# A change to a kernel

A Trainium2 kernel in raw Bass. Each change is traced through the code before it is run; then its result is given, and at the end why.

## The inputs

The reference program's inputs, by name, type and shape:

~~~text
L0_attn_x: float32 [8, 256, 128]
L0_attn_Wq: float32 [128, 128]
L0_attn_bq: float32 [128]
L0_attn_Wkd: float32 [128, 64]
L0_attn_bkd: float32 [64]
L0_attn_Wku: float32 [32, 256]
L0_attn_bku: float32 [256]
L0_attn_Wo: float32 [128, 128]
L0_attn_bo: float32 [128]
L0_ffn_shared_w1: float32 [512, 128]
L0_ffn_shared_b1: float32 [512]
L0_ffn_shared_w2: float32 [128, 512]
L0_ffn_shared_b2: float32 [128]
L0_ffn_router_w: float32 [8, 128]
L0_ffn_router_b: float32 [8]
L0_ffn_spec_w1: float32 [8, 512, 128]
L0_ffn_spec_b1: float32 [8, 512]
L0_ffn_spec_w2: float32 [8, 128, 512]
L0_ffn_spec_b2: float32 [8, 128]
L0_c: float32 [8, 128]
L0_wmod: float32 [128, 768]
L1_attn_alpha: float32 [1, 1, 128]
L1_attn_fc_w: float32 [128, 128]
L1_attn_fc_b: float32 [128]
L1_attn_fc_r_w: float32 [128, 128]
L1_attn_fc_r_b: float32 [128]
L1_attn_fc_i_w: float32 [128, 128]
L1_attn_fc_i_b: float32 [128]
L1_attn_fc_gate_w: float32 [128, 128]
L1_attn_fc_gate_b: float32 [128]
L1_attn_norm_w: float32 [128]
L1_attn_norm2_w: float32 [128]
L1_attn_mlp_gate_w: float32 [384, 128]
L1_attn_mlp_gate_b: float32 [384]
L1_attn_mlp_fc_w: float32 [384, 128]
L1_attn_mlp_fc_b: float32 [384]
L1_attn_out_w: float32 [128, 384]
L1_attn_out_b: float32 [128]
L1_ffn_Wg: float32 [128, 8]
L1_ffn_W1: float32 [8, 128, 256]
L1_ffn_W3: float32 [8, 128, 256]
L1_ffn_W2: float32 [8, 256, 128]
L1_c: float32 [8, 128]
L1_wmod: float32 [128, 768]
~~~

## The kernel

This version passes the check below. Parts that the changes do not touch are left out, as marked.

~~~python
import concourse.bass as bass
from concourse import mybir
from contextlib import ExitStack
TOK, D, BATCHES, SEQ = 2048, 128, 8, 256
BLK, NBLK = 512, 4
HEADS, HD, GROUPS = 16, 8, 4
UNITS = BATCHES * GROUPS
E0, F0 = 9, 512
# ... lines 9 to 15 stand in the diff
    at, out = 0, {}
    for name, width in widths.items():
        out[name] = at
        at += width
    return out, at
VAT, VN = columns(VECS)
MAT_AT, MN = columns(MATS)
def build(nc, xT, wmod, vecs, mats, kmats, rows, b2, w0, w1, comb0, comb1, outT):
    f32, r32, bf16 = mybir.dt.float32, mybir.dt.float32r, mybir.dt.bfloat16
    ALU, ACT, AX = mybir.AluOpType, mybir.ActivationFunctionType, mybir.AxisListType
    ctx = ExitStack()
    with ctx:
        def sb(name, shape, dt=f32):
            return ctx.enter_context(nc.sbuf_tensor(name, shape, dt))
        def sem(name):
            return ctx.enter_context(nc.semaphore(name))
        def f(ap):
            return ap.bitcast(f32)
        def blk(tile, t, n=BLK):
            return tile[:, t * n:(t + 1) * n]
        X = sb("X", [128, TOK])
        HN = sb("HN", [128, TOK])
        HH = sb("HH", [128, TOK], r32)
        HL = sb("HL", [128, TOK], r32)
        XC = sb("XC", [128, TOK])
        STAT = sb("STAT", [128, TOK])
        AR = sb("AR", [128, 17408])
        RA = sb("RA", [128, 8192], r32)
        WS = sb("WS", [128, 1024])
        WH = sb("WH", [128, 2, 1024], r32)
        WL = sb("WL", [128, 2, 1024], r32)
        V = sb("V", [128, VN])
# ... lines 48 to 54 stand in the diff
        MC = sb("MC", [128, 2, 2, 8])
        GS = sb("GS", [128, 2, 2, 8])
        GA = sb("GA", [128, 2, 2, 8])
        MG = sb("MG", [128, 2, 2, 8])
        BI = sb("BI", [128, 2, 4])
        SC = sb("SC", [128, 16])
        CON = sb("CON", [128, 4])
        OND = sb("OND", [128, 128])
        IDF = sb("IDF", [128, 128])
        IDB = sb("IDB", [128, 128], bf16)
        MQ = sb("MQ", [128, 256])
        MKK = sb("MKK", [128, 128], bf16)
        SP = sb("SP", [128, 4])
        PS = ctx.enter_context(nc.psum_tensor("PS", [128, 8, 512], f32))
        def vec(name, i=0):
            return V[:, VAT[name] + i:VAT[name] + i + 1]
        def mat(name, i=0, n=128):
# ... lines 72 to 78 stand in the diff
        QKX = RA[:, 0:2048].rearrange("p (g k n) -> p g k n", g=4, k=2)
        QX, KX = QKX[:, :, 0, :], QKX[:, :, 1, :]
        QM = RA[:, 2048:2560].rearrange("p (r n) -> p r n", r=2)
# ... lines 82 to 89 stand in the diff
        SU = sb("SU", [128, 2, 256])
        G = AR[:, 0:2048].rearrange("p (c n) -> p c n", c=4)
        SG = AR[:, 2048:3072].rearrange("p (c n) -> p c n", c=2)
        YW = AR[:, 3072:4096].rearrange("p (r n) -> p r n", r=2)
        ACC = AR[:, 4096:6144]
        WB = AR[:, 6144:10240].rearrange("p (r n) -> p r n", r=2)
        CT = AR[:, 10240:12288]
        GH = RA[:, 0:4096].rearrange("p (r c n) -> p r c n", r=2, c=4)
        GL = RA[:, 4096:8192].rearrange("p (r c n) -> p r c n", r=2, c=4)
        R_, I_, GATE, HS, A_, SA = (AR[:, 2048 * i:2048 * (i + 1)] for i in range(6))
        H2 = AR[:, 12288:14336]
        GG = AR[:, 14336:15872].rearrange("p (c n) -> p c n", c=3)
        PF = AR[:, 15872:17408].rearrange("p (c n) -> p c n", c=3)
        RT = {n: AR[:, 12288 + 128 * i:12416 + 128 * i].rearrange("p (i e) -> p i e", e=8)
              for i, n in enumerate(("lg", "e", "k1", "k2", "e2", "w"))}
        RM = {n: sb("RM_" + n, [128, 16]) for n in ("m", "m1", "km1", "m2", "km2", "den")}
        COMB = sb("COMB", [128, 16, E0])
        in_x = [sem(f"in_x{t}") for t in range(NBLK)]
        in_vec, in_mod, in_mats, in_k, in_rows = map(sem, ("in_vec", "in_mod", "in_mats", "in_k", "in_rows"))
        const_done, ident_done, silu_done, mod_psum, mod_done, gate_done, sp_done = map(
            sem, ("const_done", "ident_done", "silu_done", "mod_psum", "mod_done", "gate_done", "sp_done"))
        mean_done, cen_done, sq_done, var_done, lnv_done, rstd_done, nrm_done, hn_done, hh_done, hl_done = map(
            sem, ("mean_done", "cen_done", "sq_done", "var_done", "lnv_done", "rstd_done", "nrm_done",
                  "hn_done", "hh_done", "hl_done"))
        x_upd, y_scaled = sem("x_upd"), sem("y_scaled")
        out_done = sem("out_done")
        kd_done, lat_done, v_psum, vall_done, ones_done = map(
            sem, ("kd_done", "lat_done", "v_psum", "vall_done", "ones_done"))
        (proj_done, qk_evac, qx_ready, s_done, max_done, mp_ready, mt_done, qm_ready, st_done,
         exp_done, pv_done, ot_done, su_done, ls_done, rsx_done, on_done, vx_ready, wo_done) = map(
            sem, ("proj_done", "qk_evac", "qx_ready", "s_done", "max_done", "mp_ready",
                  "mt_done", "qm_ready", "st_done", "exp_done", "pv_done", "ot_done", "su_done",
                  "ls_done", "rsx_done", "on_done", "vx_ready", "wo_done"))
        l1_split = sem("l1_split")
# ... lines 124 to 129 stand in the diff
        ln_done = sem("ln_done")
        mlp_psum, gg_done, pf_done, ph_done, pl_done, z_psum, z_done = map(
            sem, ("mlp_psum", "gg_done", "pf_done", "ph_done", "pl_done", "z_psum", "z_done"))
        def moe_sems(n):
            names = ("logits", "lg", "exps", "rstep", "comb", "combT", "ct", "stored", "b2_psum", "acc_init",
                     "gate_psum", "first_gates", "w_in", "split", "wb_in0", "wb_in1", "h", "act", "prod", "gh", "lo", "y", "ymul", "acc")
            return {k: sem(f"moe{n}_{k}") for k in names}
        moe = [moe_sems(0), moe_sems(1)]
        block = ctx.enter_context(nc.Block())
        def values_of(b0, kt, a, b):
            return VX[:, b0 % 2, kt, :].rearrange("p (h c) -> p h c", c=32)[:, :, a:b]
        def centred(k):
            return {0: 0, 1: 1, 2: 2, 5: 3}[k]
        turns = [(2, 0), (2, 1), (3, 0), (2, 2), (3, 1), (2, 3), (3, 2), (3, 3)]
# ... lines 144 to 157 left out
        def _(sp):
            sp.dma_start(V[:, :], vecs).then_inc(in_vec, 16)
# ... lines 160 to 162 left out
            sp.dma_start(KM[:, :], kmats).then_inc(in_k, 16)
            sp.dma_start(M[:, :], mats).then_inc(in_mats, 16)
            sp.dma_start(ROWS[:, :], rows).then_inc(in_rows, 16)
            sp.dma_start(B2[:, :], b2).then_inc(in_rows, 16)
            for n, (w, comb, ne, width) in enumerate(((w0, comb0, E0, 1024), (w1, comb1, E1, 768))):
                s = moe[n]
                for e in range(2):
                    if e == 1:
                        sp.wait_ge(s["split"], 2)
                    elif n == 1:
                        sp.wait_ge(moe[0]["split"], 2 * E0)
# ... lines 174 to 182 left out
                    sp.wait_ge(s["ymul"], (4 if n == 0 else 8) * (e - 1))
                    sp.dma_start(WB[:, slot, :], comb[bass.ds(e, 1), :].to_broadcast([128, TOK])).then_inc(s[f"wb_in{slot}"], 16)
                with sp.Fori(0, 3) as it:
                    for u in range(2):
                        later(2 * it + 2 + u, u)
                if ne == 9:
                    later(8, 0)
            for t in range(NBLK):
                sp.wait_ge(x_upd, 4 * 3 + t + 1)
                sp.dma_start(blk(outT, t), blk(X, t)).then_inc(out_done, 16)
            sp.wait_ge(out_done, 16 * NBLK)
        @block.gpsimd
        def _(gp):
            gp.memset(CON[:, 0:1], 1e-5).then_inc(const_done, 1)
            gp.memset(CON[:, 1:2], 1e-6).then_inc(const_done, 1)
            gp.memset(CON[:, 2:3], 1.0).then_inc(const_done, 1)
            gp.memset(OND[:, :], 1.0 / D).then_inc(const_done, 1)
            for m in (IDF, IDB, MQ, MKK, MP):
                gp.memset(f(m[:]) if m is MP else m[:], 0.0).then_inc(ident_done, 1)
            gp.wait_ge(ident_done, 5)
            for m in (IDF, IDB):
                gp.affine_select(out=m[:, :], in_=m[:, :], compare_op=ALU.not_equal, fill=1.0, base=0,
                                 pattern=[[-1, 128]], channel_multiplier=1).then_inc(ident_done, 1)
            gp.affine_select(out=MQ[:, 128:256], in_=MQ[:, 128:256], compare_op=ALU.is_ge, fill=MASKED, base=0,
                             pattern=[[-1, 128]], channel_multiplier=1).then_inc(ident_done, 1)
            gp.affine_select(out=MKK[:, :], in_=MKK[:, :], compare_op=ALU.is_ge, fill=MASKED, base=0,
                             pattern=[[1, 128]], channel_multiplier=-1).then_inc(ident_done, 1)
            for b0 in range(2):
                gp.memset(VX[:, b0, :, :], 0.0).then_inc(ones_done, 1)
            gp.wait_ge(ones_done, 2)
# ... lines 213 to 219 stand in the diff
            gp.tensor_tensor(out=LL[:, :], in0=lm, in1=f(LH[:, :]), op=ALU.subtract).then_inc(l1_split, 1)
            def split_weights(n, e, slot, width):
                s = moe[n]
                gp.tensor_scalar(WH[:, slot, 0:width], WS[:, 0:width], 1.0, 0.0, ALU.mult, ALU.add)\
                  .then_inc(s["split"], 1)
                gp.wait_ge(s["split"], 2 * e + 1)
                gp.tensor_tensor(out=WL[:, slot, 0:width], in0=WS[:, 0:width], in1=f(WH[:, slot, 0:width]),
                                 op=ALU.subtract).then_inc(s["split"], 1)
            def split_hidden(k, src, t):
                if k in (3, 4):
                    gp.wait_ge(nrm_done, norm_at(k, t) + 1)
                else:
                    gp.wait_ge(hn_done, 8 * centred(k) + 2 * t + 2)
                gp.tensor_scalar(blk(HH, t), blk(src, t), 1.0, 0.0, ALU.mult, ALU.add).then_inc(hh_done, 1)
            def experts(n, ne, width):
                s = moe[n]
                def acc(m, t, e=None):
# ... lines 237 to 242 left out
                    gp.tensor_tensor(out=blk(ACC, t), in0=blk(ACC, t), in1=YW[:, t % 2, :], op=ALU.add)\
                      .then_inc(s["acc"], 1)
                gp.wait_ge(s["acc_init"], 4)
                for m in range(8):
                    acc(m, m % 4, 2 + m // 4 if m % 4 == 1 else None)
                    if m % 4 == 1:
                        split_weights(n, 2 + m // 4, m // 4, width)
                with gp.Fori(1, 3) as it:
                    for u in range(8):
                        acc(8 * it + u, u % 4, 2 * it + 2 + u // 4 if u % 4 == 1 else None)
                        if u % 4 == 1:
                            split_weights(n, 2 * it + 2 + u // 4, u // 4, width)
                for m in range(24, 32):
                    acc(m, m % 4, 8 if m == 25 and ne == 9 else None)
                    if m == 25 and ne == 9:
                        split_weights(n, 8, 0, width)
            def join(n):
# ... lines 260 to 266 stand in the diff
            for n in range(UNITS):
                if n + 3 < UNITS:
                    join(n + 3)
            gp.wait_ge(moe[0]["w_in"], 16)
            split_weights(0, 0, 0, 1024)
            for t in range(NBLK):
                split_hidden(1, HN, t)
            for c in range(4):
                gp.wait_ge(moe[0]["act"], 2 * (c + 1))
                gp.tensor_tensor(out=GL[:, 0, c, :], in0=G[:, c, :], in1=f(GH[:, 0, c, :]), op=ALU.subtract)\
                  .then_inc(moe[0]["lo"], 1)
            gp.wait_ge(moe[0]["w_in"], 32)
            split_weights(0, 1, 1, 1024)
            experts(0, E0, 1024)
            gp.wait_ge(moe[0]["y"], 4 * E0)
# ... lines 282 to 288 left out
            for t in range(NBLK):
                for c in range(3):
# ... lines 291 to 294 left out
                    gp.tensor_scalar(GH[:, t % 2, c, :], PF[:, c, :], 1.0, 0.0, ALU.mult, ALU.add)\
# ... lines 296 to 299 left out
        def _(act):
# ... lines 301 to 310 left out
            def inverse(k, t):
# ... lines 312 to 314 left out
                act.activation(blk(STAT, t), PS[:, variance_bank(k, t), :], ACT.Ln, bias=eps).then_inc(lnv_done, 1)
                act.wait_ge(lnv_done, at + 1)
                act.activation(blk(STAT, t), blk(STAT, t), ACT.Exp, scale=-0.5).then_inc(rstd_done, 1)
            def norm_stats(k, src):
                act.preload_act_table_set("natural_log_exp_and_others")
                for t in range(NBLK):
                    square(k, src, t)
                    if t > 0:
                        inverse(k, t - 1)
                inverse(k, NBLK - 1)
            def router_exp(n):
                s = moe[n]
                act.wait_ge(s["lg"], 3)
                act.activation(RT["e"][:, :, :], RT["lg"][:, :, :], ACT.Exp).then_inc(s["exps"], 1)
            act.wait_ge(in_vec, 16)
            act.activation(SC[:, :], V[:, VAT["c"]:VAT["c"] + 16], ACT.Silu).then_inc(silu_done, 1)
            norm_stats(0, XC)
            act.activation(SP[:, 0:1], vec("alpha"), ACT.Abs).then_inc(sp_done, 1)
            act.wait_ge(sp_done, 1)
            act.activation(SP[:, 1:2], SP[:, 0:1], ACT.Exp, scale=-1.0).then_inc(sp_done, 1)
            act.wait_ge(sp_done, 2)
            act.wait_ge(const_done, 4)
# ... lines 337 to 355 stand in the diff
                    if n0 >= 2:
                        act.wait_ge(pv_done, n - 1)
                    act.activation(PR[:, n0 % 2, 2 * h:2 * h + 2, :], PS[:, 2 + 2 * h:4 + 2 * h, 0:384],
                                   ACT.Exp, scale=SCALE).then_inc(exp_done, 1)
            def evac_out(n, n0):
                act.wait_ge(pv_done, n + 1)
                if n0 >= 2:
                    act.wait_ge(on_done, n - 1)
                act.activation(OT[:, n0 % 2, :], PS[:, 7, 0:256], ACT.Copy).then_inc(ot_done, 1)
            def recip(n, n0):
                act.wait_ge(su_done, n + 1)
                act.activation(SU[:, n0 % 2, :], SU[:, n0 % 2, :], ACT.Ln).then_inc(ls_done, 1)
                act.wait_ge(ls_done, n + 1)
                act.activation(SU[:, n0 % 2, :], SU[:, n0 % 2, :], ACT.Exp, scale=-1.0).then_inc(rsx_done, 1)
# ... lines 370 to 403 left out
            def gelus(m, m0, e):
                for c in range(4):
# ... lines 406 to 412 left out
                    bias = BI[:, m0 // 4 % 2, c:c + 1]
                    act.activation(G[:, c, :], PS[:, c, :], ACT.Gelu_apprx_tanh, bias=bias).then_inc(s["act"], 1)
                    act.activation(GH[:, m0 % 2, c, :], PS[:, c, :], ACT.Gelu_apprx_tanh, bias=bias)\
                       .then_inc(s["act"], 1)
                    if m0 % 4 == 3 and c == 0 and m0 < 35:
                        act.activation(BI[:, (m0 // 4 + 1) % 2, :], V[:, bass.ds(VAT["b1"] + 4 * e + 4, 4)],
                                       ACT.Copy).then_inc(bias_done, 1)
            act.activation(BI[:, 0, :], V[:, VAT["b1"]:VAT["b1"] + 4], ACT.Copy).then_inc(bias_done, 1)
# ... lines 421 to 443 left out
            for i, (p, t) in enumerate(projected):
# ... lines 445 to 447 left out
                func = (ACT.Sigmoid, ACT.Sigmoid, ACT.Gelu)[p]
                act.activation(blk((R_, I_, GATE)[p], t), PS[:, i % 8, :], func, bias=vec("pb", p))\
# ... lines 450 to 452 left out
            for t in range(NBLK):
                act.wait_ge(p1_done, evacuated(projected.index((0, t))))
                act.activation(blk(A_, t), blk(R_, t), ACT.Exp, scale=SP[:, 3:4]).then_inc(a_done, 1)
            def root(t):
# ... lines 457 to 459 left out
                act.activation(blk(SA, t), blk(SA, t), ACT.Exp, scale=0.5).then_inc(sqrt_done, 1)
# ... lines 461 to 472 left out
            for t in range(NBLK):
                for c in range(3):
# ... lines 475 to 478 left out
                    act.activation(GG[:, c, :], PS[:, c, :], ACT.Gelu, bias=vec("gb", c)).then_inc(gg_done, 1)
# ... lines 480 to 495 left out
            def upper1(m, c):
# ... lines 497 to 499 left out
                act.activation(GH[:, m % 2, c, :], G[:, c, :], ACT.Copy).then_inc(s1["gh"], 1)
            def upper_weights1(e):
                act.wait_ge(s1["w_in"], 16 * (e + 1))
                act.wait_ge(s1["y"], 4 * e - 4)
                act.activation(WH[:, e % 2, 0:768], WS[:, 0:768], ACT.Copy).then_inc(s1["split"], 1)
            def copy_gates(t):
                act.wait_ge(s1["gate_psum"], t + 1)
                act.activation(WB[:, 0, t * BLK:(t + 1) * BLK], PS[:, 4 + t, :], ACT.Copy)                   .then_inc(s1["first_gates"], 1)
            def copy_rows(t):
                act.wait_ge(s1["combT"], t + 1)
                act.activation(CT[0:E1, t * BLK:(t + 1) * BLK], PS[0:E1, 6 + t % 2, :], ACT.Copy)                   .then_inc(s1["ct"], 1)
# ... lines 511 to 530 left out
        def _(dve):
            def centre(k, t):
                dve.wait_ge(mean_done, 4 * centred(k) + t + 1)
                dve.tensor_tensor(out=blk(XC, t), in0=blk(X, t), in1=PS[:, mean_bank(k, t), :], op=ALU.subtract)\
                   .then_inc(cen_done, 1)
            def normalise(k, t):
                layer, which = k // 2 if k < 5 else 1, {0: 0, 1: 1, 2: 0, 5: 1}[k]
                dve.wait_ge(rstd_done, norm_at(k, t) + 1)
                dve.tensor_tensor(out=blk(HN, t), in0=blk(XC, t), in1=blk(STAT, t), op=ALU.mult)\
                   .then_inc(nrm_done, 1)
                dve.wait_ge(nrm_done, norm_at(k, t) + 1)
                for b in (2 * t, 2 * t + 1):
                    dve.tensor_scalar(blk(HN, b, SEQ), blk(HN, b, SEQ), MC[:, layer, which, b:b + 1],
                                      MOD[:, layer, 3 * which, b:b + 1], ALU.mult, ALU.add)\
                       .then_inc(hn_done, 1)
            def rms(k, src, weight, t):
                dve.wait_ge(rstd_done, norm_at(k, t) + 1)
                dve.scalar_tensor_tensor(out=blk(XC, t), in0=blk(src, t), scalar=vec(weight),
                                         in1=blk(STAT, t), op0=ALU.mult, op1=ALU.mult)\
                   .then_inc(nrm_done, 1)
            def rest(k, src, t):
                dve.wait_ge(hh_done, 4 * split_at(k) + t + 1)
                dve.tensor_tensor(out=blk(HL, t), in0=blk(src, t), in1=f(blk(HH, t)), op=ALU.subtract)\
                   .then_inc(hl_done, 1)
            def residual_acc(n, s, ne, t):
                dve.wait_ge(s["acc"], 4 * ne - 3 + t)
                for b in (2 * t, 2 * t + 1):
                    ins = dve.scalar_tensor_tensor(out=blk(X, b, SEQ), in0=blk(ACC, b, SEQ),
                                                   scalar=MG[:, n, 1, b:b + 1], in1=blk(X, b, SEQ),
                                                   op0=ALU.mult, op1=ALU.add)
                ins.then_inc(x_upd, 1)
            def residual_experts(t):
                dve.wait_ge(moe[0]["acc"], 4 * E0 - 7 + t)
                for b in (2 * t, 2 * t + 1):
                    ins = dve.scalar_tensor_tensor(out=blk(X, b, SEQ), in0=blk(ACC, b, SEQ),
                                                   scalar=MG[:, 0, 1, b:b + 1], in1=blk(X, b, SEQ),
                                                   op0=ALU.mult, op1=ALU.add)
                ins.then_inc(x_part, 1)
            def residual_shared(t):
                dve.wait_ge(x_part, t + 1)
                dve.wait_ge(moe[0]["y"], 4 * E0 - 3 + t)
                for b in (2 * t, 2 * t + 1):
                    ins = dve.scalar_tensor_tensor(out=blk(X, b, SEQ), in0=PS[:, 4 + t, (b % 2) * SEQ:(b % 2 + 1) * SEQ],
                                                   scalar=MG[:, 0, 1, b:b + 1], in1=blk(X, b, SEQ),
                                                   op0=ALU.mult, op1=ALU.add)
                ins.then_inc(x_upd, 1)
            def route(n, ne):
# ... lines 578 to 581 left out
                prio = V[:, VAT["prio"]:VAT["prio"] + 8].unsqueeze(1).to_broadcast([128, 16, 8])
# ... lines 583 to 591 left out
                if n == 0:
                    rb = ROWS[:, 128:136].unsqueeze(1).to_broadcast([128, 16, 8])
                    dve.wait_ge(in_rows, 32)
                    dve.tensor_tensor(out=lg, in0=lp, in1=rb, op=ALU.add).then_inc(s["lg"], 1)
# ... lines 596 to 600 left out
                dve.tensor_tensor(out=lg, in0=lg, in1=each(m), op=ALU.subtract).then_inc(s["lg"], 1)
# ... lines 602 to 604 left out
                link(dve.tensor_tensor(out=k1, in0=k1, in1=prio, op=ALU.mult))
                link(dve.tensor_reduce(km1, k1, axis=AX.X, op=ALU.max))
                link(dve.tensor_tensor(out=k1, in0=k1, in1=each(km1), op=ALU.is_equal))
                link(dve.scalar_tensor_tensor(out=e2, in0=k1, scalar=-2.0, in1=e, op0=ALU.mult, op1=ALU.add))
                link(dve.tensor_reduce(m2, e2, axis=AX.X, op=ALU.max))
                link(dve.tensor_tensor(out=k2, in0=e2, in1=each(m2), op=ALU.is_equal))
                link(dve.tensor_tensor(out=k2, in0=k2, in1=prio, op=ALU.mult))
                link(dve.tensor_reduce(km2, k2, axis=AX.X, op=ALU.max))
                link(dve.tensor_tensor(out=k2, in0=k2, in1=each(km2), op=ALU.is_equal))
                link(dve.tensor_tensor(out=k1, in0=k1, in1=k2, op=ALU.add))
                link(dve.tensor_tensor(out=w, in0=k1, in1=e, op=ALU.mult))
                link(dve.tensor_tensor(out=den, in0=m1, in1=m2, op=ALU.add))
                link(dve.reciprocal(den, den))
                dve.tensor_tensor(out=COMB[:, :, 0:8], in0=w, in1=each(den), op=ALU.mult).then_inc(s["comb"], 1)
                if ne == 9:
                    dve.memset(COMB[:, :, 8:9], 1.0).then_inc(s["comb"], 1)
            def moe_scale(s, m, m0, pair):
                slot = m0 // 4 % 2
                dve.wait_ge(s["y"], m + 1)
                dve.wait_ge(s[f"wb_in{slot}"], 16 * (pair + 1))
                if m0 >= 2:
                    dve.wait_ge(s["acc"], m - 1)
# ... lines 627 to 632 stand in the diff
            dve.wait_ge(mod_psum, 1)
            mp = PS[:, 7, 0:96].rearrange("p (l i b) -> p l i b", l=2, i=6)
            dve.tensor_copy(MOD[:, :, :, :], mp).then_inc(mod_done, 1)
            dve.tensor_scalar(MC[:, :, :, :], mp[:, :, 1::3, :], 1.0, None, ALU.add).then_inc(mod_done, 1)
            dve.wait_ge(mod_done, 2)
            gates = MOD[:, :, 2::3, :]
            dve.tensor_scalar(GS[:, :, :, :], gates, 0.0, 2.0, ALU.is_ge, ALU.mult).then_inc(gate_done, 1)
            for layer in range(2):
                dve.scalar_tensor_tensor(out=GA[:, layer, :, :], in0=gates[:, layer, :, :], scalar=-1.0,
                                         in1=gates[:, layer, :, :], op0=ALU.mult, op1=ALU.max)\
                   .then_inc(gate_done, 1)
            dve.wait_ge(gate_done, 3)
            dve.tensor_scalar(GA[:, :, :, :], GA[:, :, :, :], 0.25, None, ALU.max).then_inc(gate_done, 1)
            dve.wait_ge(gate_done, 4)
            dve.scalar_tensor_tensor(out=MG[:, :, :, :].rearrange("p l w b -> p (l w b)"),
                                     in0=GS[:, :, :, :].rearrange("p l w b -> p (l w b)"), scalar=-1.0,
                                     in1=GA[:, :, :, :].rearrange("p l w b -> p (l w b)"),
                                     op0=ALU.add, op1=ALU.mult).then_inc(gate_done, 1)
            for t in range(NBLK):
                normalise(0, t)
            def all_values(j):
                dve.wait_ge(v_psum, j + 1)
                dve.tensor_tensor(out=VALL[:, 4 * j:4 * j + 4, :],
                                  in0=PS[:, 2 + j, :].rearrange("p (i c) -> p i c", i=4),
                                  in1=ROWS[:, 0:128].unsqueeze(1).to_broadcast([128, 4, 128]), op=ALU.add)\
                   .then_inc(vall_done, 1)
            nmv = NM[:, :].rearrange("p (q j) -> p q j", q=2)
            def maxima(n, n0, h):
# ... lines 661 to 663 left out
                for q, (first, width) in enumerate(((0, 128), (128, 256))):
                    for j in range(2):
                        mm = dve.tensor_tensor_reduce(
                            out=MASKED_S[:, q, j, 0:width], in0=PS[:, j, first:first + width], in1=MQ[:, 256 - width:256],
                            scale=-1.0, scalar=-MASKED, op0=ALU.add, op1=ALU.min,
                            accum_out=NM[:, 4 * q + 2 * h + j:4 * q + 2 * h + j + 1])
                    mm.then_inc(max_done, 1)
            def spread_max(n, n0):
# ... lines 672 to 676 left out
                dve.tensor_tensor(out=f(MP[:, :, 25::32]), in0=nmv, in1=f(MP[:, :, 24::32]),
                                  op=ALU.subtract).then_inc(mp_ready, 1)
            def with_max(n, n0):
# ... lines 680 to 682 left out
                dve.tensor_tensor(out=QM[:, n0 % 2, :], in0=f(QX[:, n0 % 4, :]), in1=PS[:, 7, 256:512], op=ALU.add)\
# ... lines 684 to 688 left out
            def divide(n, n0, it):
# ... lines 690 to 694 left out
                dve.tensor_tensor(out=ON[:, n0 % 4, bass.ds((2 * it + n0 // 4) * SEQ, SEQ)],
                                  in0=OT[:, n0 % 2, :], in1=SU[:, n0 % 2, :], op=ALU.mult).then_inc(on_done, 1)
# ... lines 697 to 700 left out
            def attended(t):
                dve.wait_ge(wo_done, t + 1)
                for b in (2 * t, 2 * t + 1):
                    dve.tensor_scalar(blk(XC, b, SEQ), PS[:, 6, (b % 2) * SEQ:(b % 2 + 1) * SEQ], vec("bo"),
                                      MG[:, 0, 0, b:b + 1], ALU.add, ALU.mult).then_inc(y_scaled, 1)
                dve.wait_ge(y_scaled, 2 * t + 2)
                dve.tensor_tensor(out=blk(X, t), in0=blk(X, t), in1=blk(XC, t), op=ALU.add).then_inc(x_upd, 1)
            def step(n0, it=0):
                n = n0 + 8 * it
                if n0 + 1 < UNITS:
                    maxima(n + 1, n0 + 1, 1)
                    spread_max(n + 1, n0 + 1)
                if n0 >= 3:
                    divide(n - 3, n0 - 3, it)
                if n0 >= 2:
                    spread_sum(n - 2, n0 - 2)
                if n0 % 4 == 0 and n0 > 0:
                    place_values(2 * it + n0 // 4, n0 // 4)
                if n0 + 1 < UNITS:
                    with_max(n + 1, n0 + 1)
                if n0 + 2 < UNITS:
# ... lines 722 to 731 stand in the diff
            dve.wait_ge(sp_done, 4)
            dve.tensor_scalar(SP[:, 3:4], SP[:, 3:4], -8.0, None, ALU.mult).then_inc(sp_done, 1)
            dve.wait_ge(ident_done, 9)
            dve.wait_ge(in_rows, 32)
            all_values(0)
            all_values(1)
            maxima(0, 0, 0)
            all_values(2)
            maxima(0, 0, 1)
            spread_max(0, 0)
            with_max(0, 0)
            all_values(3)
            dve.wait_ge(ones_done, 6)
            dve.wait_ge(vall_done, 4)
# ... lines 746 to 769 left out
            route(0, E0)
            s = moe[0]
            for t in range(NBLK):
                dve.wait_ge(s["combT"], t + 1)
                dve.tensor_copy(CT[0:E0, t * BLK:(t + 1) * BLK], PS[0:E0, 6 + t % 2, :]).then_inc(s["ct"], 1)
# ... lines 775 to 777 left out
            def lower0(m, m0, between=None):
                for c in range(4):
# ... lines 780 to 784 left out
                    dve.tensor_tensor(out=GL[:, m0 % 2, c, :], in0=G[:, c, :], in1=f(GH[:, m0 % 2, c, :]),
                                      op=ALU.subtract).then_inc(s["lo"], 1)
# ... lines 787 to 824 left out
            for t in range(NBLK):
# ... lines 826 to 828 left out
                dve.scalar_tensor_tensor(out=blk(HS, t), in0=PS[:, i % 8, :], scalar=vec("pb", 3),
                                         in1=blk(I_, t), op0=ALU.add, op1=ALU.mult).then_inc(hsi_done, 1)
            def one_less_square(t):
                dve.wait_ge(a_done, t + 1)
                dve.scalar_tensor_tensor(out=blk(SA, t), in0=blk(A_, t), scalar=-1.0, in1=blk(A_, t),
                                         op0=ALU.mult, op1=ALU.mult).then_inc(sa_done, 1)
                dve.wait_ge(sa_done, 2 * t + 1)
                dve.tensor_scalar(blk(SA, t), blk(SA, t), 1.0, 1e-37, ALU.add, ALU.max).then_inc(sa_done, 1)
            def recurrence(t):
                dve.wait_ge(hsi_done, t + 1)
                dve.wait_ge(sqrt_done, t + 1)
                dve.tensor_tensor(out=blk(HS, t), in0=blk(HS, t), in1=blk(SA, t), op=ALU.mult).then_inc(s_ready, 1)
                dve.wait_ge(s_ready, t + 1)
                for b in (2 * t, 2 * t + 1):
                    dve.tensor_tensor_scan(out=blk(I_, b, SEQ), data0=blk(A_, b, SEQ), data1=blk(HS, b, SEQ),
                                           initial=0.0, op0=ALU.mult, op1=ALU.add).then_inc(scan_done, 1)
                dve.wait_ge(scan_done, 2 * t + 2)
                dve.wait_ge(p1_done, 8 + t + 1)
                dve.tensor_tensor(out=blk(H2, t), in0=blk(I_, t), in1=blk(GATE, t), op=ALU.mult).then_inc(hs2_mul, 1)
                dve.wait_ge(hs2_mul, t + 1)
                dve.tensor_tensor(out=blk(H2, t), in0=blk(H2, t), in1=blk(HN, t), op=ALU.add).then_inc(hs2_done, 1)
# ... lines 850 to 865 left out
            def mlp_mid(t):
                for c in range(3):
# ... lines 868 to 871 left out
                    dve.scalar_tensor_tensor(out=PF[:, c, :], in0=PS[:, 3 + c, :], scalar=vec("fb", c),
                                             in1=GG[:, c, :], op0=ALU.add, op1=ALU.mult).then_inc(pf_done, 1)
                for c in range(3):
                    i = 3 * t + c
                    dve.wait_ge(ph_done, i + 1)
                    dve.tensor_tensor(out=GL[:, t % 2, c, :], in0=PF[:, c, :], in1=f(GH[:, t % 2, c, :]),
                                      op=ALU.subtract).then_inc(pl_done, 1)
            def mlp_out(t):
                dve.wait_ge(z_psum, t + 1)
                dve.scalar_tensor_tensor(out=blk(XC, t), in0=PS[:, 6 + t % 2, :], scalar=vec("outb"),
                                         in1=blk(H2, t), op0=ALU.add, op1=ALU.add).then_inc(z_done, 1)
                dve.wait_ge(z_done, t + 1)
                for b in (2 * t, 2 * t + 1):
                    ins = dve.scalar_tensor_tensor(out=blk(X, b, SEQ), in0=blk(XC, b, SEQ),
                                                   scalar=MG[:, 1, 0, b:b + 1], in1=blk(X, b, SEQ),
                                                   op0=ALU.mult, op1=ALU.add)
# ... lines 888 to 907 left out
            def product1(m, c):
# ... lines 909 to 911 left out
                dve.tensor_tensor(out=G[:, c, :], in0=PS[:, 2 + c, :], in1=SG[:, c, :], op=ALU.mult)\
                   .then_inc(s1["prod"], 1)
            def weigh1(m, c):
# ... lines 915 to 920 left out
                dve.tensor_tensor(out=G[:, c, :], in0=G[:, c, :], in1=WB[:, e % 2, t * BLK:(t + 1) * BLK],
                                  op=ALU.mult).then_inc(s1["ymul"], 1)
            def lower1(m, c):
# ... lines 924 to 926 left out
                dve.tensor_tensor(out=GL[:, m % 2, c, :], in0=G[:, c, :], in1=f(GH[:, m % 2, c, :]),
                                  op=ALU.subtract).then_inc(s1["lo"], 1)
            def lower_weights1(e):
                dve.wait_ge(s1["split"], 2 * e + 1)
                dve.tensor_tensor(out=WL[:, e % 2, 0:768], in0=WS[:, 0:768], in1=f(WH[:, e % 2, 0:768]),
                                  op=ALU.subtract).then_inc(s1["split"], 1)
# ... lines 933 to 945 left out
            for t in range(NBLK):
                dve.wait_ge(s1["y"], 4 * E1 - 3 + t)
                for b in (2 * t, 2 * t + 1):
                    ins = dve.scalar_tensor_tensor(out=blk(X, b, SEQ), in0=PS[:, 4 + t, (b % 2) * SEQ:(b % 2 + 1) * SEQ],
                                                   scalar=MG[:, 1, 1, b:b + 1], in1=blk(X, b, SEQ),
                                                   op0=ALU.mult, op1=ALU.add)
                ins.then_inc(x_upd, 1)
        @block.tensor
        def _(pe):
# ... lines 955 to 982 left out
                name = ("router", "wg")[n]
                pe.wait_ge(hn_done, 8 * centred((1, 5)[n]) + 2 * t + 2)
                for i in range(4 * t, 4 * t + 4):
                    mm = pe.matmul(PS[:, 7, 8 * i:8 * i + 8], HN[:, 128 * i:128 * i + 128], mat(name, 0, 8),
                                   start=True, stop=True)
                if t == 3:
                    mm.then_inc(moe[n]["logits"], 1)
            def route_out(n, ne, t):
                s = moe[n]
                if t == 0:
                    pe.wait_ge(s["comb"], 2 if ne == 9 else 1)
                if t >= 2:
                    pe.wait_ge(s["ct"], t - 1)
                for i in range(4 * t, 4 * t + 4):
                    mm = pe.transpose(PS[0:ne, 6 + t % 2, 128 * (i % 4):128 * (i % 4) + 128], COMB[:, i, 0:ne],
                                      IDF[:, :])
                mm.then_inc(s["combT"], 1)
            pe.wait_ge(const_done, 4)
            for _ in range(7):
                pe.matmul(PS[:, 7, 0:128], OND[:, :], OND[:, :], start=True, stop=True)
            for t in range(NBLK):
                mean(0, t)
            variance(0, 0)
            variance(0, 1)
            pe.wait_ge(in_mod, 16)
            pe.wait_ge(silu_done, 1)
            for layer in range(2):
                for i in range(6):
                    mm = pe.matmul(PS[:, 7, 48 * layer + 8 * i:48 * layer + 8 * i + 8],
                                   WMOD[:, 768 * layer + 128 * i:768 * layer + 128 * i + 128],
                                   SC[:, 8 * layer:8 * layer + 8], start=True, stop=True)
            mm.then_inc(mod_psum, 1)
            variance(0, 2)
            variance(0, 3)
# ... lines 1017 to 1021 left out
            def project(n, n0, it):
                g, cols = n0 % 4, bass.ds((2 * it + n0 // 4) * SEQ, SEQ)
                if n0 >= 1:
                    pe.wait_ge(qk_evac, 4 * n)
                pe.matmul(PS[:, 6, 0:256], mat("wq", g), HN[:, cols], start=True, stop=True)
                pe.matmul(PS[:, 6, 256:512], KM[:, 128 * g:128 * g + 128], LAT[:, cols], start=True, stop=True)\
# ... lines 1028 to 1075 left out
            def out_proj(t):
                pe.wait_ge(on_done, 8 * t + 8)
                if t == 0:
                    pe.wait_ge(qk_evac, 4 * UNITS)
                else:
                    pe.wait_ge(y_scaled, 2 * t)
                for g in range(4):
                    mm = pe.matmul(PS[:, 6, :], mat("wo", g), ON[:, g, t * BLK:(t + 1) * BLK],
# ... lines 1084 to 1096 left out
                scores_t(n, n0, 0)
                scores_t(n, n0, 1)
                if n0 + 3 < UNITS:
                    project(n + 3, n0 + 3, it)
                else:
                    out_proj(n0 - 29)
                if n0 + 1 < UNITS:
                    maxima_t(n + 1, n0 + 1)
                if n0 + 2 < UNITS:
                    scores(n + 2, n0 + 2, 0)
                if n0 >= 1:
                    values(n - 1, n0 - 1, it)
            def keep_clock(count, bank=7):
                for _ in range(count):
# ... lines 1111 to 1116 stand in the diff
                mm = pe.matmul(PS[:, 2 + i // 4, 128 * (i % 4):128 * (i % 4) + 128],
                               LAT[:, 128 * i:128 * i + 128], KM[:, 512:640], start=True, stop=True)
                if i % 4 == 3:
                    mm.then_inc(v_psum, 1)
            pe.wait_ge(ident_done, 9)
            pe.wait_ge(mod_done, 2)
            pe.wait_ge(l1_split, 1)
            scores(0, 0, 0)
            project(1, 1, 0)
            scores(0, 0, 1)
            project(2, 2, 0)
            keep_clock(8)
            maxima_t(0, 0)
# ... lines 1130 to 1159 left out
            def bias_out(t):
# ... lines 1161 to 1163 left out
                pe.matmul(PS[:, 6 + t % 2, :], B2[:, :], CT[0:E0, t * BLK:(t + 1) * BLK], start=True, stop=True)\
# ... lines 1165 to 1193 left out
            def routes_between(c):
                if c == 1 or c == 2:
                    route_out(0, E0, 2 * c - 2)
                    route_out(0, E0, 2 * c - 1)
# ... lines 1198 to 1341 left out
def layouts(inputs):
    import numpy as np
    a = {k: np.asarray(v) for k, v in inputs.items()}
    f4 = np.float32
    def heads(v, parts):
        v = v.reshape(v.shape[:-1] + (4, 4, 1, 8))
        out = np.zeros(v.shape[:-2] + (4, 8), f4)
        out[..., :parts, :] = v
        return out.reshape(out.shape[:-4] + (4, 128))
    vecs = np.zeros((128, VN), f4)
    def put(name, v):
        v = v.reshape(v.shape[0], -1)
        vecs[:v.shape[0], VAT[name]:VAT[name] + v.shape[1]] = v
    bk = heads(a["L0_attn_bku"][:128], 3)
    for j in range(4):
        bk[:, 32 * j + 24:32 * j + 26] = 1.0
    row = np.arange(128) % 32 // 8
# ... lines 1359 to 1368 stand in the diff
    put("gb", a["L1_attn_mlp_gate_b"].reshape(3, 128).T)
    put("fb", a["L1_attn_mlp_fc_b"].reshape(3, 128).T)
    put("outb", a["L1_attn_out_b"])
    put("alpha", a["L1_attn_alpha"].reshape(128))
    put("norm", a["L1_attn_norm_w"])
    put("norm2", a["L1_attn_norm2_w"])
    put("bkd", a["L0_attn_bkd"])
    put("c", np.concatenate([a["L0_c"], a["L1_c"]]).T)
    put("prio", np.tile(np.arange(8, 0, -1, dtype=f4), (128, 1)))
    wo = np.zeros((128, 4, 128), f4)
    for j in range(4):
        rows = a["L0_attn_Wo"].reshape(4, 4, 8, 128)[:, j].transpose(1, 0, 2)
        wo[32 * j:32 * j + 16] = np.concatenate([rows, rows])
    l1 = [a[f"L1_attn_fc_{n}"].T for n in ("r_w", "i_w", "gate_w", "w")]
    l1 += [a["L1_attn_mlp_gate_w"].T, a["L1_attn_mlp_fc_w"].T,
           a["L1_attn_out_w"].T.reshape(3, 128, 128).transpose(1, 0, 2).reshape(128, 384)]
    mats = np.concatenate([a["L0_attn_Wkd"], heads(a["L0_attn_Wq"], 3).reshape(128, 512), wo.reshape(128, 512),
                           a["L0_ffn_router_w"].T, a["L1_ffn_Wg"]] + l1, 1)
    wk = np.concatenate([heads(a["L0_attn_Wku"][:, :128], 3).reshape(32, 512), a["L0_attn_Wku"][:, 128:]], 1)
    rows = np.concatenate([a["L0_attn_bku"][128:], a["L0_ffn_router_b"]])
    up = np.concatenate([a["L0_ffn_spec_w1"], a["L0_ffn_shared_w1"][None]]).transpose(0, 2, 1)
    down = np.concatenate([a["L0_ffn_spec_w2"], a["L0_ffn_shared_w2"][None]]).transpose(0, 2, 1)
    down = down.reshape(E0, 4, 128, 128).transpose(0, 2, 1, 3).reshape(E0, 128, 512)
    down1 = a["L1_ffn_W2"].reshape(E1, 2, 128, 128).transpose(0, 2, 1, 3).reshape(E1, 128, 256)
    return dict(
        xT=a["L0_attn_x"].reshape(TOK, D).T,
# ... lines 1395 to 1401 stand in the diff
        w1=np.concatenate([a["L1_ffn_W1"], a["L1_ffn_W3"], down1], 2),
    )
def kernel(**inputs):
    import numpy as np
    import concourse.bacc as bacc
    from concourse.bass_utils import run_bass_kernel_spmd
    nc = bacc.Bacc("TRN2", target_bir_lowering=False, num_devices=1)
    arrays, args = {}, []
    for name, value in layouts(inputs).items():
        value = np.ascontiguousarray(value)
        arrays[f"in_{name}"] = value
        args.append(nc.dram_tensor(f"in_{name}", value.shape, mybir.dt.from_np(value.dtype),
                                   kind="ExternalInput").ap())
    for n, ne in enumerate((E0, E1)):
# ... lines 1416 to 1419 left out
    return np.ascontiguousarray(r.results[0]["out_xT"].T).reshape(BATCHES, SEQ, D)
~~~

## The check

Each version is built for the chip and then run in the instruction-level simulator with its race detector on. The run must end, and the outputs must be finite and agree with the reference within bounds. A version can fail by a data race, a semaphore race, a deadlock, NaN or inf, wrong values, a read of memory that it has not written, or a refusal by the build. The simulator fills memory that was never written with NaN and refuses most reads of bytes that still belong to an earlier tile.

## Change 1, to the kernel above

~~~diff
--- before.py
+++ after.py
@@ -9,7 +9,7 @@
 E1, F1 = 8, 256
 SCALE = HD ** -0.5
 MASKED = -1e30
-VECS = dict(bo=1, bq=4, bk=4, q_sign=1, q_keep=1, k_sign=1, k_keep=1, b1=4 * E0, pb=4, gb=3, fb=3,
+VECS = dict(bo=1, bq=4, q_sign=1, q_keep=1, k_keep=1, b1=4 * E0, pb=4, gb=3, fb=3,
             outb=1, alpha=1, norm=1, norm2=1, bkd=1, c=16, prio=8)
 MATS = dict(wkd=64, wq=512, wo=512, router=8, wg=8, l1=4 * 128 + 3 * 384)
 def columns(widths):
@@ -48,7 +48,7 @@
         M = sb("M", [128, MN])
         LH = sb("LH", [128, MATS["l1"]], r32)
         LL = sb("LL", [128, MATS["l1"]], r32)
-        KM = sb("KM", [64, 640])
+        KM = sb("KM", [65, 640])
         ROWS = sb("ROWS", [128, 136])
         B2 = sb("B2", [E0, 128])
         MOD = sb("MOD", [128, 2, 6, 8])
@@ -72,7 +72,7 @@
             return M[:, MAT_AT[name] + i * n:MAT_AT[name] + (i + 1) * n]
         WMOD = AR[:, 0:1536]
         ON = AR[:, 0:8192].rearrange("p (g n) -> p g n", g=4)
-        LAT = AR[0:64, 8192:10240]
+        LAT = AR[0:65, 8192:10240]
         VALL = AR[:, 10240:12288].rearrange("p (i c) -> p i c", i=16)
         PR = AR[:, 12288:15360].rearrange("p (r j n) -> p r j n", r=2, j=4)
         VX = AR[:, 15360:17408].rearrange("p (b k n) -> p b k n", b=2, k=2)
@@ -82,8 +82,8 @@
         QKR = RA[:, 2560:3072].rearrange("p (k n) -> p k n", k=2)
         MASKED_S = STAT[:, 0:1024].rearrange("p (q j n) -> p q j n", q=2, j=2)
         QKT = sb("QKT", [128, 2, 256])
-        KEPT = sb("KEPT", [128, 2, 4])
-        SIGNED = sb("SIGNED", [128, 2, 4])
+        KEPT = sb("KEPT", [128, 4])
+        SIGNED = sb("SIGNED", [128, 4])
         NM = sb("NM", [128, 8])
         MP = sb("MP", [128, 2, 128], r32)
         OT = sb("OT", [128, 2, 256])
@@ -124,6 +124,8 @@
         x_part = sem("x_part")
         qk_bias = sem("qk_bias")
         bias_done = sem("bias_done")
+        flipped = sem("flipped")
+        latent_one = sem("latent_one")
         p1_psum, p1_done, a_done, sa_done, hsi_done, sqrt_done, s_ready, scan_done, hs2_mul, hs2_done = map(
             sem, ("p1_psum", "p1_done", "a_done", "sa_done", "hsi_done", "sqrt_done", "s_ready", "scan_done",
                   "hs2_mul", "hs2_done"))
@@ -213,7 +215,14 @@
             for b0 in range(2):
                 for kt in range(2):
                     gp.memset(values_of(b0, kt, 16, 24), 1.0).then_inc(ones_done, 1)
+            gp.wait_ge(in_k, 16)
+            km = KM[:, 0:512].rearrange("p (h r c) -> p h r c", r=4, c=8)
+            gp.tensor_scalar(km[:, :, 0:2, :], km[:, :, 0:2, :], -1.0, 0.0, ALU.mult, ALU.add).then_inc(flipped, 1)
+            gp.tensor_scalar(km[:, :, 3, :], km[:, :, 3, :], -1.0, 0.0, ALU.mult, ALU.add).then_inc(flipped, 1)
             gp.wait_ge(in_mats, 16)
+            qm = M[:, MAT_AT["wq"]:MAT_AT["wq"] + 512].rearrange("p (h r c) -> p h r c", r=4, c=8)
+            gp.tensor_scalar(qm[:, :, 0, :], qm[:, :, 0, :], -1.0, 0.0, ALU.mult, ALU.add).then_inc(flipped, 1)
+            gp.tensor_scalar(qm[:, :, 2:4, :], qm[:, :, 2:4, :], -1.0, 0.0, ALU.mult, ALU.add).then_inc(flipped, 1)
             lm = M[:, MAT_AT["l1"]:MAT_AT["l1"] + MATS["l1"]]
             gp.tensor_scalar(LH[:, :], lm, 1.0, 0.0, ALU.mult, ALU.add).then_inc(l1_split, 1)
             gp.wait_ge(l1_split, 1)
@@ -260,7 +269,7 @@
                 gp.wait_ge(qk_evac, 4 * n + 4)
                 if n >= 4:
                     gp.wait_ge(st_done, 2 * n - 6)
-                gp.tensor_tensor(out=QKX[:, n % 4, :, :], in0=QKT[:, :, :], in1=f(QKR), op=ALU.add)\
+                gp.tensor_tensor(out=QKX[:, n % 4, :, :], in0=QKT[:, :, :], in1=f(QKR), op=ALU.subtract)\
                   .then_inc(qx_ready, 2)
             for n in range(3):
                 join(n)
@@ -337,19 +346,20 @@
             act.activation(SP[:, 2:3], SP[:, 1:2], ACT.Ln, bias=CON[:, 2:3]).then_inc(sp_done, 1)
             for t in range(NBLK):
                 act.wait_ge(kd_done, t + 1)
-                act.activation(LAT[:, t * BLK:(t + 1) * BLK], PS[0:64, t, :], ACT.Gelu, bias=vec("bkd")[0:64, :])\
+                act.activation(LAT[0:64, t * BLK:(t + 1) * BLK], PS[0:64, t, :], ACT.Gelu, bias=vec("bkd")[0:64, :])\
                    .then_inc(lat_done, 1)
             def evac_proj(n, g):
                 if isinstance(n, int) and n == 0:
-                    act.wait_ge(qk_bias, 4)
+                    act.wait_ge(qk_bias, 2)
                 act.wait_ge(proj_done, n + 1)
                 if not (isinstance(n, int) and n == 0):
                     act.wait_ge(qx_ready, 2 * n)
-                for i, name in enumerate(("q", "k")):
-                    act.activation(QKT[:, i, :], PS[:, 6, 256 * i:256 * i + 256], ACT.Identity,
-                                   bias=KEPT[:, i, g:g + 1], scale=vec(name + "_keep")).then_inc(qk_evac, 1)
-                    act.activation(QKR[:, i, :], PS[:, 6, 256 * i:256 * i + 256], ACT.Identity,
-                                   bias=SIGNED[:, i, g:g + 1], scale=vec(name + "_sign")).then_inc(qk_evac, 1)
+                act.activation(QKT[:, 0, :], PS[:, 6, 0:256], ACT.Identity,
+                               bias=KEPT[:, g:g + 1], scale=vec("q_keep")).then_inc(qk_evac, 1)
+                act.activation(QKR[:, 0, :], PS[:, 6, 0:256], ACT.Identity,
+                               bias=SIGNED[:, g:g + 1]).then_inc(qk_evac, 1)
+                act.activation(QKT[:, 1, :], PS[:, 6, 256:512], ACT.Copy, scale=vec("k_keep")).then_inc(qk_evac, 1)
+                act.activation(QKR[:, 1, :], PS[:, 6, 256:512], ACT.Copy).then_inc(qk_evac, 1)
             def exps(n, n0):
                 for h in range(2):
                     act.wait_ge(st_done, 2 * n + h + 1)
@@ -627,6 +637,7 @@
                 t = m0 % 4
                 dve.tensor_tensor(out=YW[:, m0 % 2, :], in0=PS[:, 4 + m0 % 4, :],
                                   in1=WB[:, slot, t * BLK:(t + 1) * BLK], op=ALU.mult).then_inc(s["ymul"], 1)
+            dve.memset(LAT[64:65, :], 1.0).then_inc(latent_one, 1)
             dve.wait_ge(in_vec, 16)
             for t in range(NBLK):
                 centre(0, t)
@@ -722,10 +733,9 @@
                     maxima(n + 2, n0 + 2, 0)
                 if n0 + 3 >= UNITS:
                     attended(n0 - 29)
-            for i, name in enumerate(("q", "k")):
-                bias = V[:, VAT["b" + name]:VAT["b" + name] + 4]
-                dve.tensor_scalar(KEPT[:, i, :], bias, vec(name + "_keep"), None, ALU.mult).then_inc(qk_bias, 1)
-                dve.tensor_scalar(SIGNED[:, i, :], bias, vec(name + "_sign"), None, ALU.mult).then_inc(qk_bias, 1)
+            bias = V[:, VAT["bq"]:VAT["bq"] + 4]
+            dve.tensor_scalar(KEPT[:, :], bias, vec("q_keep"), None, ALU.mult).then_inc(qk_bias, 1)
+            dve.tensor_scalar(SIGNED[:, :], bias, vec("q_sign"), -1.0, ALU.mult, ALU.mult).then_inc(qk_bias, 1)
             dve.wait_ge(sp_done, 3)
             dve.scalar_tensor_tensor(out=SP[:, 3:4], in0=vec("alpha"), scalar=0.0, in1=SP[:, 2:3],
                                      op0=ALU.max, op1=ALU.add).then_inc(sp_done, 1)
@@ -1111,6 +1121,8 @@
                     pe.matmul(PS[:, bank, :], LH[:, 0:128], LH[:, 0:512], start=True, stop=True)
             pe.wait_ge(in_k, 16)
             pe.wait_ge(lat_done, 1)
+            pe.wait_ge(latent_one, 1)
+            pe.wait_ge(flipped, 4)
             project(0, 0, 0)
             pe.wait_ge(lat_done, 4)
             for i in range(16):
@@ -1359,10 +1371,8 @@
     b1 = np.concatenate([a["L0_ffn_spec_b1"], a["L0_ffn_shared_b1"][None]])
     put("bo", a["L0_attn_bo"])
     put("bq", heads(a["L0_attn_bq"], 3).T)
-    put("bk", bk.T)
     put("q_sign", np.array([1, -1, 1, 1], f4)[row])
     put("q_keep", np.array([0, 1, 0, 0], f4)[row])
-    put("k_sign", np.array([1, 1, -1, 1], f4)[row])
     put("k_keep", np.array([0, 0, 1, 0], f4)[row])
     put("b1", b1.reshape(E0, 4, 128).transpose(2, 0, 1))
     put("pb", np.stack([a[f"L1_attn_fc_{n}"] for n in ("r_b", "i_b", "gate_b", "b")], 1))
@@ -1395,7 +1405,7 @@
         wmod=np.concatenate([a["L0_wmod"], a["L1_wmod"]], 1),
         vecs=vecs,
         mats=mats,
-        kmats=np.concatenate([wk, wk]),
+        kmats=np.concatenate([wk, wk, np.concatenate([bk.reshape(1, 512), np.zeros((1, 128), f4)], 1)]),
         rows=np.tile(rows, (128, 1)),
         b2=np.concatenate([a["L0_ffn_spec_b2"], a["L0_ffn_shared_b2"][None]]),
         w0=np.concatenate([up, down], 2),
~~~

### Trace

1. Hunks in order.
 - VECS drops `bk` and `k_sign`.
 - `KM` goes from 64 to 65 partitions.
 - `LAT` becomes `AR[0:65, 8192:10240]`.
 - `KEPT` and `SIGNED` shrink to `[128, 4]`.
 - Semaphores `flipped` and `latent_one` are added.
 - GpSimd negates parts of `KM` and of the `wq` columns of `M`, with four increments of `flipped`.
 - `join` subtracts instead of adding.
 - ACT writes `LAT[0:64]`, waits `qk_bias` at 2, and evacuates q with Identity and k with Copy.
 - DVE memsets `LAT[64:65, :]`.
 - DVE computes only the two q bias tiles.
 - PE waits `latent_one` 1 and `flipped` 4.
 - `layouts` drops two `put` calls and appends a bias row to `kmats`.

2. Host shapes. `heads(a["L0_attn_bku"][:128], 3)` reshapes 128 values to (4,4,1,8), fills (4,4,4,8) and returns (4,128). `bk.reshape(1, 512)` therefore has group g at columns 128g to 128g+127, which is what `KM[:, 128 * g:128 * g + 128]` reads. With 128 zeros the row is (1,640). `wk` is (32, 640), so two copies plus one row give (65,640), equal to `KM`. The DMA `sp.dma_start(KM[:, :], kmats)` matches. The `vecs` width is `VN` on both sides, computed from the same `VECS`, and `put` no longer names the removed keys. No printed line still reads `vec("k_sign")` or `VAT["bk"]`; the old loop that built `"b" + name` is gone.

3. Who writes row 64 of `LAT` before the first read? `dve.memset(LAT[64:65, :], 1.0).then_inc(latent_one, 1)` is the first printed DVE instruction after its function definitions. Its byte range is AR columns 8192 to 10239 of partition 64. `WMOD` holds AR columns 0 to 1535, and `VALL` starts at 10240, so neither overlaps. ACT writes partitions 0 to 63 only: `LAT[0:64, ...]` with `PS[0:64, t, :]` and a `[0:64, :]` bias. PE waits `latent_one` 1 before `project(0, 0, 0)`, and every later reader of `LAT` is behind that on the PE queue. The row is written and ordered. Its start partition 64 is a quadrant start.

4. Later reuse of that row. `WB = AR[:, 6144:10240]` covers it in the expert phase. The memset's completion was seen by PE before the first projection, and the matmuls that read row 64 are the same instructions that read rows 0 to 63. Whatever orders `WB` after those matmuls covers row 64 too, so no new unordered pair arises.

5. Matmul operands. In `project`, the stationary `KM[:, 128g...]` and moving `LAT[:, cols]` both start at partition 0 with 65 partitions, both float32. In the value projection, `LAT[:, 128i...]` and `KM[:, 512:640]` also have 65 each. The added term there is 1.0 times the 128 zeros, so `VALL` is unchanged; its own bias still comes from `ROWS[:, 0:128]`. In the key projection the added term is 1.0 times the bias.

6. GpSimd flips. `gp.wait_ge(in_k, 16)` precedes the `KM` edits, and `gp.wait_ge(in_mats, 16)` precedes the `M` edits. The view `p (h r c)` with r=4, c=8 over 512 columns gives h=16. `km[:, :, 0:2, :]` is three free dims of 16, 2, 8; `km[:, :, 3, :]` is 16 by 8. The operands are SBUF, and each op is in place on the same partitions, so no core reads what another core wrote. The two `km` ops touch disjoint columns, and so do the two `qm` ops. The next GpSimd op reads only the `l1` columns of `M`.

7. Can another engine touch the flipped bytes meanwhile? `wq` is read by `mat("wq", g)` in `project`, and `KM` by `project` and the value loop. All of these follow `pe.wait_ge(flipped, 4)`. The latent projection itself is in the lines left out; its weights are `wkd`, columns apart from `wq`. The four increments all come from GpSimd, and reaching 4 needs all of them.

8. Does PE waiting on GpSimd close a cycle? Before the flips GpSimd waits only on its own `ident_done` and `ones_done` and on two DMAs. The SP issues `KM` then `M` with no wait between them in the printed lines. The next PE-dependent GpSimd wait, `qk_evac` in `join`, comes after the flips. DVE's memset waits on nothing. No cycle forms.

9. Key arithmetic by row group r. Before: `QKX = keep*x + round(sign*x)` with sign 1,1,-1,1 and keep 0,0,1,0, giving round(x), round(x), x-round(x), round(x). After: the projection is -x for r=0,1,3 and x for r=2, bias included because row 64 was flipped too. `QKR` is round(-x) = -round(x) for r=0,1,3, and `QKT - QKR` gives 0+round(x). For r=2 it is x-round(x). For the constant columns 24 and 25, the host's 1.0 becomes -1.0, then `0 - (-1) = 1`. The result agrees.

10. Query arithmetic. Sign is 1,-1,1,1 and keep is 0,1,0,0. The flip takes r=0 and r=2:4, leaving r=1. `SIGNED` is bias times q_sign times -1: -b at r=0,2,3 and +b at r=1. So `QKR` is round(-(x+b)) at r=0,2 and round(x+b) at r=1. The join gives round(x+b) and (x+b)-round(x+b), as before. At r=3 weights and bias are zero, so the value is a zero of either sign before `with_max` adds the maximum. Bias addition for the keys moves into the matmul sum, a rounding-level difference only.

11. Counts. `qk_bias` has exactly two increments now, and `evac_proj(0, ...)` waits 2. `qk_evac` still gets four increments per unit: one after each of the four activations, so `4 * n + 4` in `join` and `4 * n` in `project` hold. For n=0: 4; n=1: 8; n=31: 128, the value `out_proj` waits as `4 * UNITS`. `qx_ready` still gets 2 per join, and ACT's wait `2 * n` is unchanged, protecting `QKT` and `QKR` against reuse.

12. Are the ACT forms legal? Identity with a `[128,1]` bias and default scale is the old form less one operand. `ACT.Copy` with `scale=vec("k_keep")` is new: a pointer scale on Copy. The Trainium skill's ScalarE page gives scale and bias as immediates or per-partition pointers, and its tables page says Copy has its own operand handling without spelling it out. The bias is left at its default, so nothing shown forbids the form; a small doubt about the builder remains. Copy and Identity are fillers in every set. Slices `PS[:, 6, 0:256]` and `256:512` lie in bank 6 as before.

13. DVE `SIGNED` op: a pointer scalar plus the immediate -1.0, with `op1=ALU.mult`, legal and after `in_vec`. `KEPT[:, g:g + 1]` fits four columns for g=0..3. SBUF use does not grow through `KM`, since a `[65, 640]` tile costs the same bytes per partition as `[64, 640]`.

14. Weighing. The signs, shapes, counts and orders all close. The riskiest new access is PE's read of the flipped weights and the ones row, closed by `pe.wait_ge(latent_one, 1)` and `pe.wait_ge(flipped, 4)` ahead of `project(0, 0, 0)`. The residual doubt is the pointer scale on Copy. The forecast is that the version should pass.

Verdict before the run: it passes the check (chance of passing: 86 in 100).

### Result

The version passed the check. It also gave the right result on a Trainium2 chip.

## Why change 1 passed

A near version failed with a data race:

~~~text
RaceCondition: Serialization hazard (Pool instruction with Q7 core 4 writing SBUF partitions 64-79 then Pool instruction with Q7 core 0 writing SBUF partitions 64-79): the earlier instruction is Pool instruction #8 and engine Pool is only synchronized with Pool instructions through #4 when the current instruction issues; two Q7 cores both reading, or both writing, the same 16 SBUF partitions at the same time can corrupt data and hang the Pool engine (seen on trn2 hardware). Make the Pool engine wait for the earlier instruction's completion before it issues the current one.
Earlier instruction:
[cut]
~~~

From that version to this one:

~~~diff
--- before.py
+++ after.py
@@ -126,4 +126,5 @@
         bias_done = sem("bias_done")
         flipped = sem("flipped")
+        latent_one = sem("latent_one")
         p1_psum, p1_done, a_done, sa_done, hsi_done, sqrt_done, s_ready, scan_done, hs2_mul, hs2_done = map(
             sem, ("p1_psum", "p1_done", "a_done", "sa_done", "hsi_done", "sqrt_done", "s_ready", "scan_done",
@@ -199,5 +200,4 @@
             gp.memset(CON[:, 2:3], 1.0).then_inc(const_done, 1)
             gp.memset(OND[:, :], 1.0 / D).then_inc(const_done, 1)
-            gp.memset(LAT[64:65, :], 1.0).then_inc(const_done, 1)
             for m in (IDF, IDB, MQ, MKK, MP):
                 gp.memset(f(m[:]) if m is MP else m[:], 0.0).then_inc(ident_done, 1)
@@ -343,5 +343,5 @@
             act.activation(SP[:, 1:2], SP[:, 0:1], ACT.Exp, scale=-1.0).then_inc(sp_done, 1)
             act.wait_ge(sp_done, 2)
-            act.wait_ge(const_done, 5)
+            act.wait_ge(const_done, 4)
             act.activation(SP[:, 2:3], SP[:, 1:2], ACT.Ln, bias=CON[:, 2:3]).then_inc(sp_done, 1)
             for t in range(NBLK):
@@ -638,4 +638,5 @@
                 dve.tensor_tensor(out=YW[:, m0 % 2, :], in0=PS[:, 4 + m0 % 4, :],
                                   in1=WB[:, slot, t * BLK:(t + 1) * BLK], op=ALU.mult).then_inc(s["ymul"], 1)
+            dve.memset(LAT[64:65, :], 1.0).then_inc(latent_one, 1)
             dve.wait_ge(in_vec, 16)
             for t in range(NBLK):
@@ -1007,5 +1008,5 @@
                                       IDF[:, :])
                 mm.then_inc(s["combT"], 1)
-            pe.wait_ge(const_done, 5)
+            pe.wait_ge(const_done, 4)
             for _ in range(7):
                 pe.matmul(PS[:, 7, 0:128], OND[:, :], OND[:, :], start=True, stop=True)
@@ -1121,4 +1122,5 @@
             pe.wait_ge(in_k, 16)
             pe.wait_ge(lat_done, 1)
+            pe.wait_ge(latent_one, 1)
             pe.wait_ge(flipped, 4)
             project(0, 0, 0)
~~~

The easiest place to break was the writer of the ones row, `LAT[64:65, :]`. The passing version writes it with `dve.memset(LAT[64:65, :], 1.0).then_inc(latent_one, 1)`, and `pe.wait_ge(latent_one, 1)` stands before `project(0, 0, 0)`.

The near version wrote it on Pool, directly after `gp.memset(OND[:, :], 1.0 / D)`, with no wait between them. That operand starts at partition 64, so Q7 core 0 serves it. `OND` starts at partition 0, so core 4 serves its partitions 64-79. The message reports exactly that order: core 4 writing 64-79, then core 0. The pair is likely `OND` and the `LAT` row, since the message as printed names neither. The bytes do not overlap; the shared 16 partitions suffice.

The rule comes from the message. The Trainium skill's GPSIMD page adds that consecutive Pool instructions are no barrier between cores.

On VectorE no Q7 core takes part. The new Pool flips begin at partition 0, on `KM` (65 partitions) and `M` (128), as do the neighbouring full-height operands. Core 4 therefore serves partitions 64-79 in each of them. The simulator passed, and the chip gave the right result.

The trace in hindsight. The forecast was right. Step 3 decided it: the row is written on DVE and PE waits for `latent_one`. Recounted: `kmats` is 32 + 32 + 1 = 65 rows; `qk_evac` after unit 31 is 4 × 32 = 128; the two remaining `qk_bias` increments meet ACT's wait of 2.

Step 6 tested Pool cores only for one reading what another wrote. It did not test two cores writing the same 16 partitions, the hazard that the near version met; the start partition of 0 closes it.

Step 12 left the pointer scale on `ACT.Copy` to a guess about the builder; the run and the chip settle that form. Step 7 rested on left-out lines for the latent projection, and step 8 on the printed part of the SP queue.

To carry over. When a small write that starts at a partition other than 0 is added among Pool instructions, count the Q7 cores from each operand's start and check that no unwaited Pool instruction has a different core writing the same 16 partitions, even where the bytes are disjoint.
